# A change to a kernel

A Trainium2 kernel in raw Bass. Each change is traced through the code before it is run; then its result is given, and at the end why.

## The inputs

The reference program's inputs, by name, type and shape:

~~~text
x: float32 [4, 512, 512]
ctx_2048: float32 [4, 64, 512]
mask_BxS2_ik0: int32 [4, 64]
g_xattn: float32 [1]
g_ffn: float32 [1]
L0_xattn_Wq: float32 [512, 512]
L0_xattn_bq: float32 [512]
L0_xattn_Wk: float32 [512, 512]
L0_xattn_bk: float32 [512]
L0_xattn_Wv: float32 [512, 512]
L0_xattn_bv: float32 [512]
L0_xattn_Wo: float32 [512, 512]
L0_xattn_bo: float32 [512]
L0_xattn_ln_gamma: float32 [512]
L0_xattn_ln_beta: float32 [512]
L0_xattn_residual_scale: float32 []
L0_ffn_gate_weight: float32 [8, 512]
L0_ffn_gate_up_proj: float32 [8, 2048, 512]
L0_ffn_down_proj: float32 [8, 512, 1024]
~~~

## The kernel

This version passes the check below. Parts that the changes do not touch are left out, as marked.

~~~python
import concourse.bass as bass
from concourse import mybir
from contextlib import ExitStack
ALU = mybir.AluOpType
ACT = mybir.ActivationFunctionType
AX = mybir.AxisListType
F32 = mybir.dt.float32
F32R = mybir.dt.float32r
I32 = mybir.dt.int32
F16 = mybir.dt.float16
P = 128
H = 512
KC = H // P
NB = 4
S = 512
TT = S // P
NT = NB * TT
TOK = NB * S
T = 64
CT = (NB + 1) * T
NH, HD = 16, 32
PAIRS = NH // 2
E = 8
I = 1024
TOPK = 2
GU = 4
DH = 2
PW = 4 * 512
IC = I // P
MAXT = TOK * TOPK // P + E - 1
V_ORDER = (3, 0, 1, 2)
SLOTT = MAXT + 3
EPS = 1e-5
INV_SCALE = float(HD) ** -0.5
CLIP = 50.0 / INV_SCALE
NEG_BIG = -3.0e38
HW = H + E
LO_ROW = 32
RING = 4
def flamingo_gated_block(nc, x, ctx_t, mask, w_attn, b_cols, b_rows, gates, gate_t, w_exp, out):
    st = ExitStack()
    with st:
        def sb(name, shape, dt=F32, scope=st):
            return scope.enter_context(nc.sbuf_tensor(name, shape, dt))
        def sem(name):
            return st.enter_context(nc.semaphore(name))
        bank = [st.enter_context(nc.psum_tensor(f"bank{i}", [P, 512], F32)) for i in range(8)]
        h_dram = nc.dram_tensor("h_rows", [TOK + P, HW], F32).ap()
# ... lines 49 to 71 left out
        upper = sb("upper", [P, P], F16)
        ones = sb("ones", [P, P], F16)
        pa = ExitStack()
        o_un = sb("o_un", [P, KC, S], F32, pa)
        sc = sb("sc", [P, 2, S], F32, pa)
        ex = sb("ex", [P, 2, S], F32, pa)
        o_hi = sb("o_hi", [P, KC, S], F32R, pa)
        o_lo = sb("o_lo", [P, KC, S], F32R, pa)
        dh = sb("dh", [P, TT, H], F32, pa)
        xr = sb("xr", [P, TT, H], F32, pa)
        w_hi = sb("w_hi", [P, 2, KC, H], F32R, pa)
        w_lo = sb("w_lo", [P, 2, KC, H], F32R, pa)
        kvw = ExitStack()
        wk_hi, wk_lo, wv_hi, wv_lo = (sb(n, [P, KC, H], F32R, kvw) for n in ("wk_hi", "wk_lo", "wv_hi", "wv_lo"))
        kvw.close()
        xt_hi = sb("xt_hi", [P, KC, S], F32R, pa)
        xt_lo = sb("xt_lo", [P, KC, S], F32R, pa)
        q_hi = sb("q_hi", [P, KC, S], F32R, pa)
        q_lo = sb("q_lo", [P, KC, S], F32R, pa)
        cts = ExitStack()
        c_hi = sb("c_hi", [P, KC, CT], F32R, cts)
        c_lo = sb("c_lo", [P, KC, CT], F32R, cts)
        cts.close()
        ex_hi = sb("ex_hi", [P, RING, S], F32R, pa)
        ex_lo = sb("ex_lo", [P, RING, S], F32R, pa)
        ht = sb("ht", [P, 2, KC, P], F32, pa)
        k_all = sb("k_all", [P, KC, NB * T], F32, pa)
        crs = ExitStack()
        c_raw = sb("c_raw", [P, KC, CT], F32, crs)
        crs.close()
        v_all = sb("v_all", [P, NB + 1, H], F32, pa)
# ... lines 103 to 108 left out
        bo_two = sb("bo_two", [P, H], F32R, pa)
# ... lines 110 to 116 left out
        rows = sb("rows", [P, 4, H], F32, pa)
# ... lines 118 to 138 left out
        raw = sb("raw", [P, GU + DH, PW], F32, pe_)
# ... lines 140 to 187 left out
        def f32(ap):
            return ap.bitcast(F32)
        wload = [sem(f"attn_weights{w}_loaded") for w in range(4)]
        cload, xload, rload, crload, setup = (sem(n) for n in
            ("constants_loaded", "x_loaded", "residual_loaded", "context_loaded", "pool_setup"))
# ... lines 193 to 197 left out
        c_h, c_l, kv_mm, kv_sb, k_h, k_l, v_h, v_l = (sem(n) for n in
            ("context_hi", "context_lo", "kv_product", "kv_biased", "k_hi_placed", "k_lo_placed",
             "v_hi_placed", "v_lo_placed"))
# ... lines 201 to 211 left out
        bo_done = sem("delta_bias_split")
# ... lines 213 to 226 left out
        block = st.enter_context(nc.Block())
        def product3(eng, psum, a_hi, a_lo, b_hi, b_lo, n=KC, first=True, last=True):
            for k in range(n):
                for j, (a, b) in enumerate(((a_hi, b_hi), (a_hi, b_lo), (a_lo, b_hi))):
                    mm = eng.matmul(psum, a(k), b(k), start=(first and k == 0 and j == 0),
                                    stop=(last and k == n - 1 and j == 2))
            return mm
        weight_halves = ((wk_hi[:, :, :], wk_lo[:, :, :]), (wv_hi[:, :, :], wv_lo[:, :, :]),
                         (w_hi[:, 0, :, :], w_lo[:, 0, :, :]), (w_hi[:, 1, :, :], w_lo[:, 1, :, :]))
        def h_bank(t, tail):
            return bank[t % 2 + (4 if tail and t >= 2 else 0)]
        def v_heads(n, q, g):
            v = v_all[g * T:g * T + T, bass.ds(n + 1 - g, 1), :].rearrange("p o (m a d) -> p (o m) a d", m=KC, a=4)
            return v[:, :, 2 * q + g, :]
        def plain(eng):
            eng.wait_ge(wload[0], 16)
        @block.sync
        def _(sp):
            sp.sem_inc(x1_store, 16 * TT)
            sp.sem_inc(h_store, 16 * TT)
            sp.dma_start(c_raw[:, :, :], ctx_t).then_inc(crload, 16)
            for w in range(2):
                sp.dma_start(raw[:, w, :], w_attn[w]).then_inc(wload[w], 16)
            sp.dma_start(xs[:, :, :], x_b[0]).then_inc(xload, 16)
            for w in range(2, 4):
                sp.dma_start(raw[:, w, :], w_attn[w]).then_inc(wload[w], 16)
            def stores(n):
                for t in range(TT):
                    sp.wait_ge(x1_done, n * TT + t + 1)
                    sp.dma_start(out_rows[n * TT + t], xr[:, t, :]).then_inc(x1_store, 16)
                    sp.wait_ge(h_done, n * TT + t + 1)
                    sp.dma_start(h_rows[n * TT + t], dh[:, t, :]).then_inc(h_store, 16)
            def batch(b, back, front):
                if front:
                    sp.wait_ge(hs_done, b * TT + TT)
                    sp.dma_start(xs[:, :, :], x_b[b + 1]).then_inc(xload, 16)
                if back:
                    stores(b - 1)
                sp.wait_ge(x1_store, (b + 1) * 16 * TT)
                sp.dma_start(xr[:, :, :], x_b[b]).then_inc(rload, 16)
            batch(0, False, True)
            with sp.Fori(1, NB - 1) as b:
                batch(b, True, True)
            batch(NB - 1, True, False)
            sp.wait_ge(o_l, NT)
            sp.wait_ge(e_l, NB * PAIRS)
            for p in range(2):
                sp.dma_start(raw[:, p, :], w_exp[0, p]).then_inc(raw_in[p], 16)
            sp.wait_ge(d_mm, NT)
            for p in range(2, GU):
                sp.dma_start(raw[:, p, :], w_exp[0, p]).then_inc(raw_in[p], 16)
            stores(NB - 1)
            sp.wait_ge(x1_store, 16 * (NT + TT))
            sp.wait_ge(h_store, 16 * (NT + TT))
            sp.wait_ge(lg_done, TT + NT)
            for p in range(GU, GU + DH):
                sp.dma_start(raw[:, p, :], w_exp[0, p]).then_inc(raw_in[p], 16)
            sp.wait_ge(cw_ready, 1)
            sp.dma_start(h_cw, cw[:, :, :]).then_inc(cw_store, 16)
            sp.wait_ge(gath, 16)
            with sp.Fori(1, E) as e:
                for p in range(GU):
                    sp.wait_ge(gu_split, (e - 1) * GU + p + 1)
                    sp.dma_start(raw[:, p, :], w_exp[e, p]).then_inc(raw_in[p], 16)
                for p in range(DH):
                    sp.wait_ge(dn_split, (e - 1) * DH + p + 1)
                    sp.dma_start(raw[:, GU + p, :], w_exp[e, GU + p]).then_inc(raw_in[GU + p], 16)
        @block.vector
        def _(dve):
# ... lines 296 to 298 left out
            dve.wait_ge(c_h, 1)
            dve.tensor_tensor(c_lo[:, :, :], c_raw[:, :, :], f32(c_hi[:, :, :]), ALU.subtract).then_inc(c_l, 1)
            def split_weight(w):
                hi, lo = (a.rearrange("p k n -> p (k n)") for a in weight_halves[w])
                dve.wait_ge(w_hi_done, w + 1)
                if w == 3:
                    dve.scalar_tensor_tensor(out=lo, in0=raw[:, w, :], scalar=tg[:, 2:3], in1=f32(hi),
                                             op0=ALU.mult, op1=ALU.subtract).then_inc(w_lo_done, 1)
                else:
                    dve.tensor_tensor(lo, raw[:, w, :], f32(hi), ALU.subtract).then_inc(w_lo_done, 1)
            def ln_statistics(n, tiles=range(TT)):
                for t in tiles:
                    if t == 0:
                        dve.wait_ge(xload, (n + 1) * 16)
                    bn = dve.bn_stats(st_a[:, t, :], xs[:, t, :])
                if TT - 1 not in tiles:
                    return
                bn.then_inc(ln_stats, 1)
                plain(dve)
                dve.wait_ge(ln_stats, n + 1)
                for t in range(TT):
                    bn = dve.bn_aggr(mv_a[:, t, :], st_a[:, t, :])
                bn.then_inc(ln_mean, 1)
                dve.wait_ge(ln_mean, n + 1)
                dve.tensor_scalar(mn_a[:, :], mv_a[:, :, 0], -1.0, None, ALU.mult)
                dve.tensor_scalar(ve_a[:, :], mv_a[:, :, 1], EPS, None, ALU.add).then_inc(ln_var, 1)
            def x_low(n, k):
                dve.wait_ge(xt_h, n * KC + k + 1)
                dve.tensor_tensor(xt_lo[:, k, :], bank[k % 2][:, :], f32(xt_hi[:, k, :]),
                                  ALU.subtract).then_inc(xt_l, 1)
            def q_low(n, m):
                dve.wait_ge(q_h, n * KC + m + 1)
                dve.scalar_tensor_tensor(out=q_lo[:, m, :], in0=bank[2 + m % 2][:, :], scalar=bcol[:, 0, m:m + 1],
                                         in1=f32(q_hi[:, m, :]), op0=ALU.add, op1=ALU.subtract).then_inc(q_l, 1)
            def k_low(n):
                for g in range(4):
                    r = slice(g * HD, g * HD + HD)
                    c = slice((g % 2) * T, (g % 2) * T + T)
                    dve.wait_ge(k_h, n * 4 + g + 1)
                    dve.tensor_tensor(kbd_lo[r, :, c], k_all[r, :, bass.ds(n * T, T)], f32(kbd_hi[r, :, c]),
                                      ALU.subtract).then_inc(k_l, 1)
            def v_low(n):
                for i in range(4):
                    q, g = i // 2, i % 2
                    r = slice(g * T, g * T + T)
                    dve.wait_ge(v_h, n * 4 + i + 1)
                    dve.tensor_tensor(vbd_lo[r, :, q, 2 * q + g, :], v_heads(n, q, g),
                                      f32(vbd_hi[r, :, q, 2 * q + g, :]), ALU.subtract).then_inc(v_l, 1)
            def invert_sums(n):
                dve.wait_ge(den_c, n + 1)
                dve.reciprocal(rden[:, :], den[:, :]).then_inc(den_r, 1)
                dve.wait_ge(den_r, n + 1)
                dve.tensor_scalar(r_two[0:LO_ROW + NH, :], rden[:, :], 1.0, None, ALU.mult).then_inc(r_h, 1)
                dve.wait_ge(r_h, n + 1)
                dve.tensor_tensor(r_two[2 * LO_ROW:3 * LO_ROW + NH, :], rden[:, :], f32(r_two[0:LO_ROW + NH, :]),
                                  ALU.subtract).then_inc(r_l, 1)
            def normalise(n, m):
                dve.wait_ge(r_mm, n * KC + m + 1)
                dve.wait_ge(o_ev, n * KC + m + 1)
                dve.tensor_tensor(o_un[:, m, :], bank[m % 2][:, :], o_un[:, m, :], ALU.mult).then_inc(o_nd, 1)
            def update_and_residual(n, u, r):
                if r is not None:
# ... lines 361 to 363 left out
                    dve.scalar_tensor_tensor(out=xr[:, r, :], in0=dh[:, r, :], scalar=rs[:, r:r + 1],
                                             in1=xr[:, r, :], op0=ALU.mult, op1=ALU.add).then_inc(x1_done, 1)
                    dve.wait_ge(x1_done, n * TT + r + 1)
                    dve.bn_stats(st6h[:, r, :], xr[:, r, :]).then_inc(hstats, 1)
# ... lines 368 to 374 left out
                if r is not None:
                    dve.wait_ge(hmean, n * TT + r + 1)
                    dve.tensor_scalar(veh[:, r:r + 1], mvh[:, r, 1:2], EPS, None, ALU.add).then_inc(hvar, 1)
                if u is not None:
                    plain(dve)
                    dve.wait_ge(dstats, n * TT + u + 1)
                    dve.bn_aggr(mv[:, u, :], st6[:, u, :]).then_inc(dmean, 1)
                    dve.wait_ge(dmean, n * TT + u + 1)
                    dve.tensor_scalar(ve[:, u:u + 1], mv[:, u, 1:2], EPS, None, ALU.add).then_inc(dvar, 1)
                    dve.wait_ge(h_store, (n + 1) * 16 * TT)
                    dve.scalar_tensor_tensor(out=dh[:, u, :], in0=bank[2 + u % 2][:, :], scalar=mv[:, u, 0:1],
                                             in1=rows[:, 2, :], op0=ALU.subtract, op1=ALU.mult).then_inc(dgam, 1)
            def keep_logits(n, t):
                dve.wait_ge(lg_mm, n * TT + t + 1)
                dve.tensor_copy(logits[:, bass.ds(n * TT + t, 1), :].rearrange("p a e -> p (a e)"),
                                h_bank(t, True)[:, 0:E]).then_inc(lg_done, 1)
            def clip(b, s, first=False):
                dve.wait_ge(s_mm, b * PAIRS + s + 1)
                if not first:
                    dve.wait_ge(s_exp, b * PAIRS + s - 1)
                dve.tensor_scalar(sc[:, s % 2, :], bank[4 + s % 2][:, :], lim[:, bass.ds(b, 1)], -CLIP,
                                  ALU.min, ALU.max).then_inc(s_clip, 1)
            def batch(b, back, front):
                if back:
                    for m in range(KC):
                        normalise(b - 1, m)
                clip(b, 2)
                clip(b, 3)
                if front:
                    ln_statistics(b + 1)
                if back:
                    update_and_residual(b - 1, 0, None)
                clip(b, 4)
                clip(b, 5)
                if back:
                    update_and_residual(b - 1, 1, 0)
                    update_and_residual(b - 1, 2, 1)
                if front and back:
                    x_low(b + 1, 0)
                    x_low(b + 1, 1)
                clip(b, 6)
                clip(b, 7)
                if front:
                    if not back:
                        x_low(b + 1, 0)
                        x_low(b + 1, 1)
                    x_low(b + 1, 2)
                    x_low(b + 1, 3)
                if back:
                    update_and_residual(b - 1, 3, 2)
                    update_and_residual(b - 1, None, 3)
                if front:
                    k_low(b + 1)
                    q_low(b + 1, 0)
                invert_sums(b)
                if front:
                    q_low(b + 1, 1)
                    clip(b + 1, 0)
                    clip(b + 1, 1)
                    v_low(b + 1)
                    q_low(b + 1, 2)
                    q_low(b + 1, 3)
                if not back:
                    split_weight(3)
            split_weight(0)
            split_weight(1)
            ln_statistics(0)
            dve.wait_ge(cload, 80)
            dve.tensor_scalar(tg[:, 2:3], gsc[:, 2:3], 0.0, 0.3, ALU.max, ALU.min).then_inc(dset, 1)
            dve.tensor_scalar(lim[:, :], mask_sb[:, :], 0.5, 2.0 * CLIP, ALU.is_gt, ALU.mult).then_inc(dset, 1)
            dve.wait_ge(dset, 2)
            dve.wait_ge(gates_ready, 1)
            dve.tensor_scalar(lim[:, :], lim[:, :], -CLIP, None, ALU.add).then_inc(dset, 1)
            dve.tensor_scalar(rows[:, 1, :], rows[:, 1, :], tg[:, 2:3], None, ALU.mult).then_inc(dset, 1)
            dve.tensor_scalar(rows[:, 2:4, :], rows[:, 2:4, :], tg[:, 0:1], None, ALU.mult).then_inc(dset, 1)
            dve.wait_ge(dset, 5)
            dve.wait_ge(setup, 22)
            dve.tensor_scalar(bo_two[0:1, :], rows[0:1, 1, :], 1.0, None, ALU.mult).then_inc(bo_done, 1)
            dve.tensor_scalar(bo_two[LO_ROW:LO_ROW + 1, :], rows[LO_ROW:LO_ROW + 1, 1, :], 1.0, None,
                              ALU.mult).then_inc(bo_done, 1)
            dve.wait_ge(bo_done, 2)
            dve.tensor_tensor(bo_two[LO_ROW:LO_ROW + 1, :], rows[LO_ROW:LO_ROW + 1, 1, :],
                              f32(bo_two[LO_ROW:LO_ROW + 1, :]), ALU.subtract).then_inc(bo_done, 1)
            dve.wait_ge(kv_mm, 1)
            for h in range(2):
                dve.tensor_tensor(k_all[:, 2 * h:2 * h + 2, :], bank[6 + h][:, :].rearrange("p (k t) -> p k t", k=2),
                                  bcol[:, 1, 2 * h:2 * h + 2].unsqueeze(2).to_broadcast([P, 2, NB * T]),
                                  ALU.add).then_inc(kv_sb, 1)
            def v_bias(i, places):
                dve.wait_ge(kv_mm, i + 2)
                for place in places:
                    dve.tensor_tensor(v_all[:, place, :], bank[2 + (place - 1) % NB][:, :], rows[:, 0, :],
                                      ALU.add).then_inc(kv_sb, 1)
            v_bias(0, (NB, 0))
            x_low(0, 0)
            x_low(0, 1)
            split_weight(2)
            v_bias(1, (1,))
            x_low(0, 2)
            x_low(0, 3)
            v_bias(2, (2,))
            k_low(0)
            v_low(0)
            v_bias(3, (3,))
            q_low(0, 0)
            q_low(0, 1)
            clip(0, 0, True)
            clip(0, 1, True)
            q_low(0, 2)
            q_low(0, 3)
            batch(0, False, True)
            with dve.Fori(1, NB - 1) as b:
                batch(b, True, True)
            batch(NB - 1, True, False)
            normalise(NB - 1, 0)
            for m in range(KC):
                if m < KC - 1:
                    normalise(NB - 1, m + 1)
                dve.wait_ge(o_h, (NB - 1) * KC + m + 1)
                dve.tensor_tensor(o_lo[:, m, :], o_un[:, m, :], f32(o_hi[:, m, :]), ALU.subtract).then_inc(o_l, 1)
            for t in range(TT + 1):
                update_and_residual(NB - 1, t if t < TT else None, t - 1 if t > 0 else None)
            for t in range(TT):
                keep_logits(NB - 1, t)
            def split_lo(dst, hi, p, done):
                dve.tensor_tensor(dst.rearrange("p k n -> p (k n)"), raw[:, p, :],
                                  f32(hi.rearrange("p k n -> p (k n)")), ALU.subtract).then_inc(done, 1)
            def first_gu(p):
                dve.wait_ge(gu_hi, p + 1)
                split_lo(g_lo[:, p, :, :], g_hi[:, p, :, :], p, gu_split)
            step = [0]
            def link(ins):
                step[0] += 1
                ins.then_inc(rt, 1)
                dve.wait_ge(rt, step[0])
            def bc(ap):
                return ap.to_broadcast(NE3)
            dve.wait_ge(rt_pool, 12)
            dve.wait_ge(lg_done, TT + NT)
            def bc(ap):
                return ap.to_broadcast(NE3)
            def choose(c, lg, m):
                link(dve.tensor_reduce(m[:, :, 0], lg, AX.X, ALU.max))
                link(dve.tensor_tensor(eq[:, :, :], lg, bc(m[:, :, :]), ALU.is_equal))
                link(dve.scalar_tensor_tensor(out=tmp3[:, :, :], in0=eq[:, :, :], scalar=-float(E),
                                              in1=iota_e[:, :, :], op0=ALU.mult, op1=ALU.add))
                link(dve.tensor_reduce(i1[:, :, 0], tmp3[:, :, :], AX.X, ALU.min))
                link(dve.tensor_tensor(oh[:, c, :, :], iota_e2[:, :, :], bc(i1[:, :, :]), ALU.is_equal))
# ... lines 523 to 582 left out
            dve.tensor_tensor(gt_lo[:, :, :].rearrange("p k n -> p (k n)"), bank[6][:, :],
                              f32(gt_hi[:, :, :].rearrange("p k n -> p (k n)")), ALU.subtract).then_inc(gt_l, 1)
            first_gu(1)
            first_gu(2)
            first_gu(3)
            used = dve.value_load(n_tiles[0:1, 0:1], min_val=1, max_val=MAXT)
            with dve.Fori(0, used) as g:
# ... lines 590 to 592 left out
                def hidden_lo(p):
                    dve.wait_ge(hd_h, g * GU + p + 1)
                    dve.tensor_tensor(hd_lo[:, 2 * p:2 * p + 2, :].rearrange("p k n -> p (k n)"),
                                      bank[4 + p % 2][:, 0:256],
                                      f32(hd_hi[:, 2 * p:2 * p + 2, :].rearrange("p k n -> p (k n)")),
                                      ALU.subtract).then_inc(hd_l, 1)
                def next_lo(p):
                    dve.wait_ge(gu_hi, expert * GU + GU + p + 1)
                    split_lo(g_lo[:, p, :, :], g_hi[:, p, :, :], p, gu_split)
                def down_lo(p):
                    dve.wait_ge(dn_h, expert * DH + p + 1)
                    split_lo(dn_lo[:, p, :, :], dn_hi[:, p, :, :], GU + p, dn_split)
                with dve.If(first):
                    down_lo(0)
                for p in range(GU):
                    dve.wait_ge(silu_done, g * GU + p + 1)
                    dve.tensor_tensor(hid[:, p, :], silu[:, p, :], bank[p][:, 256:512], ALU.mult).then_inc(hid_done, 1)
                    if p >= 2:
                        hidden_lo(p - 2)
# ... lines 612 to 620 left out
                dve.tensor_tensor(gt_lo[:, :, :].rearrange("p k n -> p (k n)"), bank[6][:, :],
                                  f32(gt_hi[:, :, :].rearrange("p k n -> p (k n)")), ALU.subtract).then_inc(gt_l, 1)
                with dve.If(last):
                    next_lo(2)
                    next_lo(3)
        @block.gpsimd
        def _(pool):
            pool.memset(ident[:, :], 0.0).then_inc(setup, 1)
            pool.wait_ge(setup, 1)
            pool.affine_select(out=ident[:, :], in_=ident[:, :], compare_op=ALU.not_equal, fill=1.0,
                               base=0, pattern=[[-1, P]], channel_multiplier=1).then_inc(setup, 1)
            pool.memset(mhalf[:, :], -0.5).then_inc(setup, 1)
            for tile in (kbd_hi, kbd_lo, vbd_hi, vbd_lo, hsel, two_rows, bo_two, bsel, r_two):
                pool.memset(f32(tile[:]), 0.0).then_inc(setup, 1)
            pool.memset(ones_s[:, :, :, :], 1.0).then_inc(setup, 1)
            pool.memset(den[:, :], 1.0).then_inc(setup, 1)
# ... lines 637 to 651 left out
            def ln_inverse(n):
                pool.wait_ge(ln_var, n + 1)
                pool.tensor_tensor(rs_a[:, :], ve_a[:, :], mhalf[:, :], ALU.pow).then_inc(ln_rstd, 1)
                pool.wait_ge(ln_rstd, n + 1)
                pool.tensor_tensor(nm_a[:, :], mn_a[:, :], rs_a[:, :], ALU.mult).then_inc(ln_bias, 1)
            def o_low(n, m):
                pool.wait_ge(o_h, n * KC + m + 1)
                pool.tensor_tensor(o_lo[:, m, :], o_un[:, m, :], f32(o_hi[:, m, :]), ALU.subtract).then_inc(o_l, 1)
            def add_beta(n, t):
                pool.wait_ge(rload, (n + 1) * 16)
                pool.tensor_tensor(xr[:, t, :], xr[:, t, :], rows[:, 3, :], ALU.add).then_inc(xb_done, 1)
            def inverse_delta(n, t):
                pool.wait_ge(dvar, n * TT + t + 1)
                pool.tensor_tensor(rs[:, t:t + 1], ve[:, t:t + 1], mhalf[:, 0:1], ALU.pow).then_inc(drstd, 1)
            def inverse_h(n, t):
                pool.wait_ge(hvar, n * TT + t + 1)
                pool.tensor_tensor(rsh[:, t:t + 1], veh[:, t:t + 1], mhalf[:, 0:1], ALU.pow).then_inc(hrstd, 1)
                plain(pool)
                pool.wait_ge(hrstd, n * TT + t + 1)
                pool.tensor_scalar(nmh[:, t:t + 1], mvh[:, t, 0:1], rsh[:, t:t + 1], -1.0,
                                   ALU.mult, ALU.mult).then_inc(hbias, 1)
            def ex_low(b, s):
                pool.wait_ge(e_h, b * PAIRS + s + 1)
                pool.tensor_tensor(ex_lo[:, s % RING, :], ex[:, s % 2, :], f32(ex_hi[:, s % RING, :]),
                                   ALU.subtract).then_inc(e_l, 1)
            def batch(b, back, front):
                if back:
                    o_low(b - 1, 0)
                    o_low(b - 1, 1)
                    add_beta(b - 1, 0)
                    o_low(b - 1, 2)
                    o_low(b - 1, 3)
                    add_beta(b - 1, 1)
                ex_low(b, 2)
                ex_low(b, 3)
                if front:
                    ln_inverse(b + 1)
                if back:
                    inverse_delta(b - 1, 0)
                    add_beta(b - 1, 2)
                ex_low(b, 4)
                ex_low(b, 5)
                if back:
                    inverse_delta(b - 1, 1)
                    inverse_h(b - 1, 0)
                    add_beta(b - 1, 3)
                    inverse_delta(b - 1, 2)
                    inverse_h(b - 1, 1)
                ex_low(b, 6)
                ex_low(b, 7)
                if back:
                    inverse_delta(b - 1, 3)
                    inverse_h(b - 1, 2)
                    inverse_h(b - 1, 3)
                if front:
                    ex_low(b + 1, 0)
                    ex_low(b + 1, 1)
            pool.wait_ge(setup, 22)
            ln_inverse(0)
            def pattern(ap, pat, base_, cm):
                pool.iota(ap, pattern=pat, base=base_, channel_multiplier=cm,
                          allow_small_or_imprecise_dtypes=True).then_inc(rt_pool, 1)
# ... lines 714 to 755 left out
            def gather(rows):
                pool.indirect_dma_start(out=xg[:, 0:HW], out_offset=None, in_=h_dram[:, :],
                                        in_offset=bass.IndirectOffsetOnAxis(ap=rows, axis=0)
                                        ).then_inc(gath, 16)
# ... lines 760 to 792 left out
        def _(act):
# ... lines 794 to 797 left out
            act.dma_start(gate_w[:, :, :], gate_t).then_inc(cload, 16)
            act.dma_start(rows[:, :, :], b_rows.partition_broadcast(P)).then_inc(cload, 16)
            act.wait_ge(crload, 16)
            act.activation(c_hi[:, :, :], c_raw[:, :, :], ACT.Copy).then_inc(c_h, 1)
            def split_weight(w):
                act.wait_ge(wload[w], 16)
                hi = weight_halves[w][0].rearrange("p k n -> p (k n)")
                if w == 3:
                    act.wait_ge(dset, 1)
                    act.activation(hi, raw[:, w, :], ACT.Copy, scale=tg[:, 2:3]).then_inc(w_hi_done, 1)
                else:
                    act.activation(hi, raw[:, w, :], ACT.Copy).then_inc(w_hi_done, 1)
            def normalise_x(n, tiles=range(TT)):
                act.wait_ge(ln_bias, n + 1)
                for t in tiles:
                    act.activation(hs[:, t, :], xs[:, t, :], ACT.Identity, scale=rs_a[:, t:t + 1],
                                   bias=nm_a[:, t:t + 1]).then_inc(hs_done, 1)
            def x_high(n, chunks=range(KC)):
                for k in chunks:
                    act.wait_ge(xt_tr, n * KC + k + 1)
                    act.activation(xt_hi[:, k, :], bank[k % 2][:, :], ACT.Copy).then_inc(xt_h, 1)
            def q_high(n, m):
                act.wait_ge(q_mm, n * KC + m + 1)
                act.activation(q_hi[:, m, :], bank[2 + m % 2][:, :], ACT.Identity,
                               bias=bcol[:, 0, m:m + 1]).then_inc(q_h, 1)
            def k_high(n):
                for g in range(4):
                    r = slice(g * HD, g * HD + HD)
                    act.activation(kbd_hi[r, :, (g % 2) * T:(g % 2) * T + T], k_all[r, :, bass.ds(n * T, T)],
                                   ACT.Copy).then_inc(k_h, 1)
            def v_high(n):
                for i in range(4):
                    q, g = i // 2, i % 2
                    act.activation(vbd_hi[g * T:g * T + T, :, q, 2 * q + g, :], v_heads(n, q, g),
                                   ACT.Copy).then_inc(v_h, 1)
            def o_high(n, m):
                act.wait_ge(o_nd, n * KC + m + 1)
                act.activation(o_hi[:, m, :], o_un[:, m, :], ACT.Copy).then_inc(o_h, 1)
            def normalise_h(n, t):
                act.wait_ge(x1_done, n * TT + t + 1)
                act.wait_ge(hbias, n * TT + t + 1)
                act.activation(dh[:, t, :], xr[:, t, :], ACT.Identity, scale=rsh[:, t:t + 1],
                               bias=nmh[:, t:t + 1]).then_inc(h_done, 1)
            def h_copy(n, t, tail=False):
                act.wait_ge(h_tr, n * TT + t + 1)
                if tail and t >= 2:
                    act.wait_ge(lg_mm, n * TT + t - 1)
                act.activation(ht[:, t % 2, :, :].rearrange("p k n -> p (k n)"), h_bank(t, tail)[:, :],
                               ACT.Copy).then_inc(h_ev, 1)
            def keep_logits(n, t):
                act.wait_ge(lg_mm, n * TT + t + 1)
                act.activation(logits[:, bass.ds(n * TT + t, 1), :].rearrange("p a e -> p (a e)"),
                               h_bank(t, False)[:, 0:E], ACT.Copy).then_inc(lg_done, 1)
            def exp_and_high(b, s, first=False):
                act.wait_ge(s_clip, b * PAIRS + s + 1)
                if not first:
                    act.wait_ge(e_l, b * PAIRS + s - 1)
                act.activation(ex[:, s % 2, :], sc[:, s % 2, :], ACT.Exp, scale=INV_SCALE).then_inc(s_exp, 1)
                act.wait_ge(s_exp, b * PAIRS + s + 1)
                if not first:
                    act.wait_ge(pair_mm, b * PAIRS + s - RING + 1)
                act.activation(ex_hi[:, s % RING, :], ex[:, s % 2, :], ACT.Copy).then_inc(e_h, 1)
            def batch(b, back, front):
                def exps(s):
                    act.wait_ge(s_clip, b * PAIRS + s + 1)
                    act.wait_ge(e_l, b * PAIRS + s - 1)
                    act.activation(ex[:, s % 2, :], sc[:, s % 2, :], ACT.Exp, scale=INV_SCALE).then_inc(s_exp, 1)
                    act.wait_ge(s_exp, b * PAIRS + s + 1)
                    if s >= RING or back:
                        act.wait_ge(pair_mm, b * PAIRS + s - RING + 1)
                    act.activation(ex_hi[:, s % RING, :], ex[:, s % 2, :], ACT.Copy).then_inc(e_h, 1)
                def o_copy(m):
                    act.wait_ge(pair_mm, b * PAIRS + 2 * m + 2)
                    if back:
                        act.wait_ge(o_l, (b - 1) * KC + m + 1)
                    act.activation(o_un[:, m, :], bank[6][:, :], ACT.Copy).then_inc(o_ev, 1)
# ... lines 874 to 938 left out
                    split_weight(3)
            split_weight(0)
            split_weight(1)
            act.wait_ge(cload, 80)
            act.activation(tg[:, 0:2], gsc[:, 0:2], ACT.Tanh).then_inc(gates_ready, 1)
            normalise_x(0)
            x_high(0, range(0, 2))
            split_weight(2)
            x_high(0, range(2, KC))
            act.wait_ge(setup, 22)
            act.wait_ge(pad_store, 48)
            act.wait_ge(kv_sb, 5)
            k_high(0)
            v_high(0)
            q_high(0, 0)
            q_high(0, 1)
            exp_and_high(0, 0, True)
            exp_and_high(0, 1, True)
            q_high(0, 2)
# ... lines 958 to 964 left out
            def split_hi(dst, p, done):
                act.activation(dst.rearrange("p k n -> p (k n)"), raw[:, p, :], ACT.Copy).then_inc(done, 1)
            def first_gu(p):
                act.wait_ge(raw_in[p], 16)
                split_hi(g_hi[:, p, :, :], p, gu_hi)
# ... lines 970 to 996 left out
                def hidden_hi(p):
                    act.wait_ge(hd_tr, g * GU + p + 1)
                    act.activation(hd_hi[:, 2 * p:2 * p + 2, :].rearrange("p k n -> p (k n)"),
                                   bank[4 + p % 2][:, 0:256], ACT.Copy).then_inc(hd_h, 1)
                def next_hi(p):
                    act.wait_ge(raw_in[p], expert * 16 + 32)
                    split_hi(g_hi[:, p, :, :], p, gu_hi)
                def down_hi(p):
                    act.wait_ge(raw_in[GU + p], expert * 16 + 16)
                    split_hi(dn_hi[:, p, :, :], GU + p, dn_h)
# ... lines 1007 to 1035 left out
        def _(pe):
            pe.sem_inc(y_ready, 1)
            pe.wait_ge(setup, 22)
            def stay_busy(n, psum):
                for _ in range(n):
                    pe.transpose(psum[:, 0:P], ident[:, :], ident[:, :])
            def x_transposes(n, chunks=range(KC)):
                pe.wait_ge(hs_done, n * TT + TT)
                for k in chunks:
                    if k >= 2:
                        pe.wait_ge(xt_l, n * KC + k - 1)
                    for t in range(TT):
                        tr = pe.transpose(bank[k % 2][:, t * P:(t + 1) * P], hs[:, t, k * P:(k + 1) * P], ident[:, :])
                    tr.then_inc(xt_tr, 1)
            def q_product(n, m):
                if m == 0:
                    pe.wait_ge(xt_l, n * KC + KC)
                product3(pe, bank[2 + m % 2][:, :],
                         lambda k: w_hi[:, 0, k, m * P:(m + 1) * P], lambda k: w_lo[:, 0, k, m * P:(m + 1) * P],
                         lambda k: xt_hi[:, k, :], lambda k: xt_lo[:, k, :]).then_inc(q_mm, 1)
            def scores(b, m):
                pe.wait_ge(q_l, b * KC + m + 1)
                if m == 0:
                    pe.wait_ge(k_l, b * 4 + 4)
                else:
                    pe.wait_ge(s_clip, b * PAIRS + 2 * m)
                for j, (k_, q_) in enumerate(((kbd_hi, q_hi), (kbd_hi, q_lo), (kbd_lo, q_hi))):
                    for half in range(2):
                        r = slice(half * 64, half * 64 + 64)
                        mm = pe.matmul(bank[4 + half][:, :], k_[r, m, :], q_[r, m, :], start=(j == 0), stop=(j == 2))
                        if j == 2:
                            mm.then_inc(s_mm, 1)
            def pv(b, s, back):
                m, j = s // 2, s % 2
                pe.wait_ge(e_l, b * PAIRS + s + 1)
                if s == 0:
                    pe.wait_ge(v_l, b * 4 + 4)
                if j == 0 and (m >= 1 or back):
                    pe.wait_ge(o_ev, b * KC + m)
                if s == 0 and back:
                    pe.wait_ge(den_c, b)
                product3(pe, bank[6][:, :],
                         lambda k: vbd_hi[:, m, j, :, :].rearrange("p a d -> p (a d)"),
                         lambda k: vbd_lo[:, m, j, :, :].rearrange("p a d -> p (a d)"),
# ... lines 1080 to 1085 left out
            def spread(n, m):
                if m == 0:
                    pe.wait_ge(r_l, n + 1)
                    pe.wait_ge(lg_done, n * TT + TT)
                if m >= 2:
                    pe.wait_ge(o_nd, n * KC + m - 1)
                for half in range(2):
                    cols = slice(half * (S // 2), (half + 1) * (S // 2))
                    mm = pe.matmul(bank[m % 2][:, cols], bsel[:, half, m, :, :].rearrange("p a d -> p (a d)"), r_two[:, :],
                                   start=True, stop=True)
                mm.then_inc(r_mm, 1)
            def o_product(n, t):
                if t >= 2:
                    pe.wait_ge(dgam, n * TT + t - 1)
                for k in range(KC):
                    if t == 0:
                        pe.wait_ge(o_l, n * KC + k + 1)
                    mm = product3(pe, bank[2 + t % 2][:, :],
                                  lambda _: o_hi[:, k, t * P:(t + 1) * P], lambda _: o_lo[:, k, t * P:(t + 1) * P],
                                  lambda _: w_hi[:, 1, k, :], lambda _: w_lo[:, 1, k, :],
                                  n=1, first=(k == 0), last=False)
                pe.matmul(bank[2 + t % 2][:, :], two_rows[:, :], bo_two[:, :], start=False, stop=True).then_inc(d_mm, 1)
            def h_transposes(n, t, tail=False):
                pe.wait_ge(h_done, n * TT + t + 1)
                if t >= 2 and not tail:
                    pe.wait_ge(lg_done, n * TT + TT + t - 1)
                for k in range(KC):
                    tr = pe.transpose(h_bank(t, tail)[:, k * P:(k + 1) * P], dh[:, t, k * P:(k + 1) * P], ident[:, :])
                tr.then_inc(h_tr, 1)
            def router(n, t, tail=False):
                pe.wait_ge(h_ev, n * TT + t + 1)
                for k in range(KC):
                    mm = pe.matmul(h_bank(t, tail)[:, 0:E], ht[:, t % 2, k, :], gate_w[:, k, :],
                                   start=(k == 0), stop=(k == KC - 1))
                mm.then_inc(lg_mm, 1)
            def first_part(b):
                scores(b, 0)
                pe.wait_ge(q_l, b * KC + 1)
                q_product(b, 2)
                pe.wait_ge(q_l, b * KC + 2)
                q_product(b, 3)
            def batch(b, back, front):
                if back:
                    spread(b - 1, 0)
# ... lines 1130 to 1198 left out
            for m in range(KC):
                mm = product3(pe, bank[6 + m // 2][:, (m % 2) * NB * T:(m % 2 + 1) * NB * T],
                              lambda k: wk_hi[:, k, m * P:(m + 1) * P], lambda k: wk_lo[:, k, m * P:(m + 1) * P],
                              lambda k: c_hi[:, k, 0:NB * T], lambda k: c_lo[:, k, 0:NB * T])
            mm.then_inc(kv_mm, 1)
            pe.wait_ge(w_lo_done, 2)
            for i, n in enumerate(V_ORDER):
                two = slice(n * T, n * T + 2 * T)
                product3(pe, bank[2 + n][:, :], lambda k: c_hi[:, k, two], lambda k: c_lo[:, k, two],
                         lambda k: wv_hi[:, k, :], lambda k: wv_lo[:, k, :]).then_inc(kv_mm, 1)
                if i < 2:
                    x_transposes(0, range(2 * i, 2 * i + 2))
            pe.wait_ge(w_lo_done, 3)
            pe.wait_ge(kv_sb, 5)
            q_product(0, 0)
            pe.wait_ge(kv_sb, 6)
            q_product(0, 1)
            pe.wait_ge(kv_sb, 2 + NB + 1)
            pe.wait_ge(bo_done, 3)
            first_part(0)
            batch(0, False, True)
            with pe.Fori(1, NB - 1) as b:
                batch(b, True, True)
            batch(NB - 1, True, False)
            for m in range(KC):
# ... lines 1224 to 1252 left out
            def slot_rows(n):
                pe.wait_ge(gath, n * 16 + 16)
                for k in range(KC):
                    tr = pe.transpose(bank[6][:, k * P:(k + 1) * P], xg[:, k * P:(k + 1) * P], ident[:, :])
                tr.then_inc(gt_tr, 1)
# ... lines 1258 to 1260 left out
            with pe.Fori(0, used) as g:
                expert = pe.value_load(tile_tab[0:1, bass.ds(g, 1), 0:1].rearrange("p a b -> p (a b)"), min_val=0, max_val=E - 1)
                def hidden_t(p):
                    pe.wait_ge(hid_done, g * GU + p + 1)
                    pe.wait_ge(hd_l, g * GU + p + 1)
                    for c in range(2):
                        tr = pe.transpose(bank[4 + p % 2][:, c * P:(c + 1) * P], hid[:, p, c * P:(c + 1) * P], ident[:, :])
                    tr.then_inc(hd_tr, 1)
                def down(c):
                    if c % 2 == 0:
                        pe.wait_ge(hd_l, g * GU + c // 2 + 3)
                    if c % 4 == 0:
                        pe.wait_ge(dn_split, expert * DH + c // 4 + 1)
                    if c == 0:
                        pe.wait_ge(y_ready, g + 1)
                    mm = product3(pe, bank[7][:, :], lambda k: hd_hi[:, c, :], lambda k: hd_lo[:, c, :],
                                  lambda k: dn_hi[:, c // 4, c % 4, :], lambda k: dn_lo[:, c // 4, c % 4, :],
                                  n=1, first=(c == 0), last=(c == IC - 1))
                    if c == IC - 1:
                        mm.then_inc(y_mm, 1)
                pe.wait_ge(gt_l, g + 1)
                for p in range(GU):
                    pe.wait_ge(gu_split, expert * GU + p + 1)
                    product3(pe, bank[p][:, :], lambda k: gt_hi[:, k, :], lambda k: gt_lo[:, k, :],
                             lambda k: g_hi[:, p, k, :], lambda k: g_lo[:, p, k, :]).then_inc(gu_mm, 1)
                    if p >= 2:
                        hidden_t(p - 2)
# ... lines 1288 to 1297 left out
def kernel(x, ctx_2048, mask_BxS2_ik0, g_xattn, g_ffn, L0_xattn_Wq, L0_xattn_bq, L0_xattn_Wk, L0_xattn_bk,
# ... lines 1299 to 1303 left out
    def c(a):
        return np.ascontiguousarray(np.asarray(a))
    def by_rows(w):
        return np.asarray(w).T.reshape(-1, P, w.shape[0]).transpose(1, 0, 2)
    mask = np.tile(np.asarray(mask_BxS2_ik0).T, (2, 1))
    ctx_t = np.asarray(ctx_2048)[[0, 1, 2, 3, 0]].transpose(2, 0, 1).reshape(KC, P, CT).transpose(1, 0, 2)
    w_attn = np.stack([by_rows(w).reshape(P, KC * H) for w in (L0_xattn_Wk, L0_xattn_Wv, L0_xattn_Wq, L0_xattn_Wo)])
# ... lines 1311 to 1321 left out
    for name, a in ins.items():
        arrays[f"in_{name}"] = c(a)
        aps[name] = nc.dram_tensor(f"in_{name}", a.shape, mybir.dt.from_np(a.dtype), kind="ExternalInput").ap()
    out = nc.dram_tensor("out_rows", [TOK + P, H], F32, kind="ExternalOutput").ap()
# ... lines 1326 to 1329 left out
~~~

## The check

Each version is built for the chip and then run in the instruction-level simulator with its race detector on. The run must end, and the outputs must be finite and agree with the reference within bounds. A version can fail by a data race, a semaphore race, a deadlock, NaN or inf, wrong values, a read of memory that it has not written, or a refusal by the build. The simulator fills memory that was never written with NaN and refuses most reads of bytes that still belong to an earlier tile.

## Change 1, to the kernel above

~~~diff
--- before.py
+++ after.py
@@ -29,6 +29,7 @@
 IC = I // P
 MAXT = TOK * TOPK // P + E - 1
 V_ORDER = (3, 0, 1, 2)
+V_BANK = (2, 3, 7, 5)
 SLOTT = MAXT + 3
 EPS = 1e-5
 INV_SCALE = float(HD) ** -0.5
@@ -75,23 +76,26 @@
         o_un = sb("o_un", [P, KC, S], F32, pa)
         sc = sb("sc", [P, 2, S], F32, pa)
         ex = sb("ex", [P, 2, S], F32, pa)
+        cts = ExitStack()
+        c_hi = sb("c_hi", [P, KC, CT], F32R, cts)
+        c_lo = sb("c_lo", [P, KC, CT], F32R, cts)
+        cts.close()
         o_hi = sb("o_hi", [P, KC, S], F32R, pa)
         o_lo = sb("o_lo", [P, KC, S], F32R, pa)
+        vw = ExitStack()
+        wv_hi, wv_lo = (sb(n, [P, KC, H], F32R, vw) for n in ("wv_hi", "wv_lo"))
+        vw.close()
         dh = sb("dh", [P, TT, H], F32, pa)
         xr = sb("xr", [P, TT, H], F32, pa)
         w_hi = sb("w_hi", [P, 2, KC, H], F32R, pa)
         w_lo = sb("w_lo", [P, 2, KC, H], F32R, pa)
         kvw = ExitStack()
-        wk_hi, wk_lo, wv_hi, wv_lo = (sb(n, [P, KC, H], F32R, kvw) for n in ("wk_hi", "wk_lo", "wv_hi", "wv_lo"))
+        wk_hi, wk_lo = (sb(n, [P, KC, H], F32R, kvw) for n in ("wk_hi", "wk_lo"))
         kvw.close()
         xt_hi = sb("xt_hi", [P, KC, S], F32R, pa)
         xt_lo = sb("xt_lo", [P, KC, S], F32R, pa)
         q_hi = sb("q_hi", [P, KC, S], F32R, pa)
         q_lo = sb("q_lo", [P, KC, S], F32R, pa)
-        cts = ExitStack()
-        c_hi = sb("c_hi", [P, KC, CT], F32R, cts)
-        c_lo = sb("c_lo", [P, KC, CT], F32R, cts)
-        cts.close()
         ex_hi = sb("ex_hi", [P, RING, S], F32R, pa)
         ex_lo = sb("ex_lo", [P, RING, S], F32R, pa)
         ht = sb("ht", [P, 2, KC, P], F32, pa)
@@ -245,10 +249,9 @@
             sp.sem_inc(x1_store, 16 * TT)
             sp.sem_inc(h_store, 16 * TT)
             sp.dma_start(c_raw[:, :, :], ctx_t).then_inc(crload, 16)
-            for w in range(2):
-                sp.dma_start(raw[:, w, :], w_attn[w]).then_inc(wload[w], 16)
+            sp.dma_start(raw[:, 0, :], w_attn[0]).then_inc(wload[0], 16)
             sp.dma_start(xs[:, :, :], x_b[0]).then_inc(xload, 16)
-            for w in range(2, 4):
+            for w in range(1, 4):
                 sp.dma_start(raw[:, w, :], w_attn[w]).then_inc(wload[w], 16)
             def stores(n):
                 for t in range(TT):
@@ -263,6 +266,8 @@
                 if back:
                     stores(b - 1)
                 sp.wait_ge(x1_store, (b + 1) * 16 * TT)
+                if not back:
+                    sp.wait_ge(kv_mm, 5)
                 sp.dma_start(xr[:, :, :], x_b[b]).then_inc(rload, 16)
             batch(0, False, True)
             with sp.Fori(1, NB - 1) as b:
@@ -437,24 +442,17 @@
                 if not back:
                     split_weight(3)
             split_weight(0)
-            split_weight(1)
             ln_statistics(0)
             dve.wait_ge(cload, 80)
             dve.tensor_scalar(tg[:, 2:3], gsc[:, 2:3], 0.0, 0.3, ALU.max, ALU.min).then_inc(dset, 1)
             dve.tensor_scalar(lim[:, :], mask_sb[:, :], 0.5, 2.0 * CLIP, ALU.is_gt, ALU.mult).then_inc(dset, 1)
+            split_weight(1)
             dve.wait_ge(dset, 2)
             dve.wait_ge(gates_ready, 1)
             dve.tensor_scalar(lim[:, :], lim[:, :], -CLIP, None, ALU.add).then_inc(dset, 1)
             dve.tensor_scalar(rows[:, 1, :], rows[:, 1, :], tg[:, 2:3], None, ALU.mult).then_inc(dset, 1)
             dve.tensor_scalar(rows[:, 2:4, :], rows[:, 2:4, :], tg[:, 0:1], None, ALU.mult).then_inc(dset, 1)
             dve.wait_ge(dset, 5)
-            dve.wait_ge(setup, 22)
-            dve.tensor_scalar(bo_two[0:1, :], rows[0:1, 1, :], 1.0, None, ALU.mult).then_inc(bo_done, 1)
-            dve.tensor_scalar(bo_two[LO_ROW:LO_ROW + 1, :], rows[LO_ROW:LO_ROW + 1, 1, :], 1.0, None,
-                              ALU.mult).then_inc(bo_done, 1)
-            dve.wait_ge(bo_done, 2)
-            dve.tensor_tensor(bo_two[LO_ROW:LO_ROW + 1, :], rows[LO_ROW:LO_ROW + 1, 1, :],
-                              f32(bo_two[LO_ROW:LO_ROW + 1, :]), ALU.subtract).then_inc(bo_done, 1)
             dve.wait_ge(kv_mm, 1)
             for h in range(2):
                 dve.tensor_tensor(k_all[:, 2 * h:2 * h + 2, :], bank[6 + h][:, :].rearrange("p (k t) -> p k t", k=2),
@@ -463,25 +461,32 @@
             def v_bias(i, places):
                 dve.wait_ge(kv_mm, i + 2)
                 for place in places:
-                    dve.tensor_tensor(v_all[:, place, :], bank[2 + (place - 1) % NB][:, :], rows[:, 0, :],
+                    dve.tensor_tensor(v_all[:, place, :], bank[V_BANK[(place - 1) % NB]][:, :], rows[:, 0, :],
                                       ALU.add).then_inc(kv_sb, 1)
             v_bias(0, (NB, 0))
             x_low(0, 0)
             x_low(0, 1)
             split_weight(2)
-            v_bias(1, (1,))
             x_low(0, 2)
             x_low(0, 3)
-            v_bias(2, (2,))
+            v_bias(1, (1,))
             k_low(0)
             v_low(0)
-            v_bias(3, (3,))
+            v_bias(2, (2,))
             q_low(0, 0)
             q_low(0, 1)
             clip(0, 0, True)
             clip(0, 1, True)
+            v_bias(3, (3,))
             q_low(0, 2)
             q_low(0, 3)
+            dve.wait_ge(setup, 22)
+            dve.tensor_scalar(bo_two[0:1, :], rows[0:1, 1, :], 1.0, None, ALU.mult).then_inc(bo_done, 1)
+            dve.tensor_scalar(bo_two[LO_ROW:LO_ROW + 1, :], rows[LO_ROW:LO_ROW + 1, 1, :], 1.0, None,
+                              ALU.mult).then_inc(bo_done, 1)
+            dve.wait_ge(bo_done, 2)
+            dve.tensor_tensor(bo_two[LO_ROW:LO_ROW + 1, :], rows[LO_ROW:LO_ROW + 1, 1, :],
+                              f32(bo_two[LO_ROW:LO_ROW + 1, :]), ALU.subtract).then_inc(bo_done, 1)
             batch(0, False, True)
             with dve.Fori(1, NB - 1) as b:
                 batch(b, True, True)
@@ -942,13 +947,13 @@
             act.wait_ge(cload, 80)
             act.activation(tg[:, 0:2], gsc[:, 0:2], ACT.Tanh).then_inc(gates_ready, 1)
             normalise_x(0)
-            x_high(0, range(0, 2))
             split_weight(2)
-            x_high(0, range(2, KC))
+            x_high(0)
             act.wait_ge(setup, 22)
             act.wait_ge(pad_store, 48)
+            act.wait_ge(kv_sb, 2)
+            k_high(0)
             act.wait_ge(kv_sb, 5)
-            k_high(0)
             v_high(0)
             q_high(0, 0)
             q_high(0, 1)
@@ -1053,6 +1058,13 @@
                 product3(pe, bank[2 + m % 2][:, :],
                          lambda k: w_hi[:, 0, k, m * P:(m + 1) * P], lambda k: w_lo[:, 0, k, m * P:(m + 1) * P],
                          lambda k: xt_hi[:, k, :], lambda k: xt_lo[:, k, :]).then_inc(q_mm, 1)
+            def v_product(i):
+                n = V_ORDER[i]
+                two = slice(n * T, n * T + 2 * T)
+                if i == 3:
+                    pe.wait_ge(kv_sb, 2)
+                product3(pe, bank[V_BANK[n]][:, :], lambda k: c_hi[:, k, two], lambda k: c_lo[:, k, two],
+                         lambda k: wv_hi[:, k, :], lambda k: wv_lo[:, k, :]).then_inc(kv_mm, 1)
             def scores(b, m):
                 pe.wait_ge(q_l, b * KC + m + 1)
                 if m == 0:
@@ -1070,6 +1082,9 @@
                 pe.wait_ge(e_l, b * PAIRS + s + 1)
                 if s == 0:
                     pe.wait_ge(v_l, b * 4 + 4)
+                    if not back:
+                        pe.wait_ge(kv_sb, 2 + NB + 1)
+                        pe.wait_ge(bo_done, 3)
                 if j == 0 and (m >= 1 or back):
                     pe.wait_ge(o_ev, b * KC + m)
                 if s == 0 and back:
@@ -1120,6 +1135,7 @@
                 mm.then_inc(lg_mm, 1)
             def first_part(b):
                 scores(b, 0)
+                v_product(3)
                 pe.wait_ge(q_l, b * KC + 1)
                 q_product(b, 2)
                 pe.wait_ge(q_l, b * KC + 2)
@@ -1202,19 +1218,16 @@
                               lambda k: c_hi[:, k, 0:NB * T], lambda k: c_lo[:, k, 0:NB * T])
             mm.then_inc(kv_mm, 1)
             pe.wait_ge(w_lo_done, 2)
-            for i, n in enumerate(V_ORDER):
-                two = slice(n * T, n * T + 2 * T)
-                product3(pe, bank[2 + n][:, :], lambda k: c_hi[:, k, two], lambda k: c_lo[:, k, two],
-                         lambda k: wv_hi[:, k, :], lambda k: wv_lo[:, k, :]).then_inc(kv_mm, 1)
-                if i < 2:
-                    x_transposes(0, range(2 * i, 2 * i + 2))
+            v_product(0)
+            x_transposes(0, range(0, 2))
+            v_product(1)
+            x_transposes(0, range(2, KC))
+            v_product(2)
             pe.wait_ge(w_lo_done, 3)
             pe.wait_ge(kv_sb, 5)
             q_product(0, 0)
             pe.wait_ge(kv_sb, 6)
             q_product(0, 1)
-            pe.wait_ge(kv_sb, 2 + NB + 1)
-            pe.wait_ge(bo_done, 3)
             first_part(0)
             batch(0, False, True)
             with pe.Fori(1, NB - 1) as b:
~~~

### Trace

1. The diff in order.
- `V_BANK = (2, 3, 7, 5)`: PSUM banks of the four V products.
- Allocation: `c_hi`/`c_lo` move under `o_hi`/`o_lo`; `wv_hi`/`wv_lo` under `dh`/`xr`; `wk_*` alone stay under `xt_*`.
- `sp`: `xs` load goes ahead of weight 1; the first `xr` load waits `kv_mm` 5.
- `dve`: `split_weight(1)` later; `bo_two` split moved to just before `batch(0)`; `v_bias` uses `V_BANK` and three calls move.
- `act`: `split_weight(2)` before `x_high(0)`; `k_high(0)` after `kv_sb` 2.
- `pe`: `v_product(i)`; two waits moved into `pv`; `v_product(3)` inside `first_part`; the product loop unrolled.

2. Space. `c_hi` + `c_lo` = 2 x 4 x 320 x 4 = 10240 B, covered by `o_hi` + `o_lo` = 16384 B. `wv_*` = 2 x 8192 = 16384 B, covered by `dh` + `xr` = 16384 B. `wk_*` = 16384 B, covered by `xt_*`. The old `kvw` and `cts` were likewise wholly covered, so neither the sum nor later addresses change.

3. Can `xr` be loaded while `wv_lo` is still read? The reader is `v_product`, four calls; `kv_mm` gets 1 from the K products and 1 per V product, so 5 means the last one finished. `if not back: sp.wait_ge(kv_mm, 5)` stands before the first `xr` DMA. The writer of `wv_lo`, `split_weight(1)`, precedes it through `w_lo_done` 2. The wait protects the load.

4. `dh` over `wv_hi`: its first printed write is the DVE `scalar_tensor_tensor` into `dh[:, u, :]` in batch 1. That queue passed `v_bias(3)`, which waits `kv_mm` 3 + 2 = 5. ACT's write of `dh` waits `x1_done`, which is later still. `o_hi` over `c_hi`/`c_lo`: ACT `o_high` waits `o_nd`, signalled by DVE `normalise` after that same `v_bias(3)`; `o_lo` waits `o_h`. All V reads of `c_*` are then finished.

5. `xt_hi` over `wk_hi`: ACT writes it after `xt_tr` 1, from a transpose issued after every K product. The Trainium skill's TensorE page states that matmuls complete in program order, and a transpose is a matmul, so `wk_*` has been read. `xt_lo` waits `xt_h`. `q_*` and `ex_*` no longer lie over an early weight or context.

6. Banks. `v_product(0)`: n = 3, bank 5; (1): n = 0, bank 2; (2): n = 1, bank 3; (3): n = 2, bank 7. `v_bias`: places 4 and 0 give (place-1)%4 = 3, bank 5; place 1 bank 2; place 2 bank 3; place 3 bank 7. Each reads the bank its `kv_mm` count (2, 3, 4, 5) announces.

7. Overwrites of these banks. `kv_sb` counts: K bias 2, `v_bias(0)` 4, then 5, 6, 7. Bank 2 is rewritten by `q_product(0, 0)` after `kv_sb` 5; bank 3 by `q_product(0, 1)` after 6; bank 5 by `scores(0, 0)`, later than both, needing only 4. Bank 7 held K halves; `v_product(3)` waits `kv_sb` 2, when both are read. Bank 4 is no longer a V bank, so `scores` meets no V data there. The skill's PSUM page makes two engines in one bank and quadrant an error, so each handover needs the wait; each has one.

8. The removed `kv_sb` 7 and `bo_done` 3 waits. Both reappear in `pv` at `s == 0` when `not back`. `pv` writes bank 6, and K bias left that bank at `kv_sb` 2. Its remaining lines are left out; if they write bank 7, `kv_sb` 7 puts the `v_bias(3)` read first. `bo_two` is read by `o_product(0, t)`, which waits `o_l`; that chain runs through the pair products, hence behind `pv(0, 0)`.

9. Does the reordering deadlock? DVE: K bias; `v_bias(0)` (`kv_mm` 2); `x_low` 0, 1 (ACT `x_high` after its `split_weight(2)`, which needs only `wload[2]`); `split_weight(2)`; `x_low` 2, 3 (PE transposes chunks 2 and 3 after `xt_l` 1 and 2); `v_bias(1)` gives `kv_sb` 5. ACT has `k_high` at 2 and `v_high` at 5, so `k_low` and `v_low` proceed; `v_bias(2)` gives 6. PE meanwhile does `q_product(0, 0)` at 5 and `q_product(0, 1)` at 6. `q_low` 0 and 1 follow, then `scores(0, 0)`, the two clips, `v_product(3)`, `v_bias(3)`. `q_product(0, 2)` needs `q_l` 1, available. `bo_done` 3 follows `q_low(0, 3)`, and `pv(0, 0)` needs nothing circular. SP has all four attention weight loads and the batch 1 `xs` load issued before it waits `kv_mm` 5. No cycle.

10. Early DVE and ACT moves. `split_weight(1)` waits `w_hi_done` 2, signalled by ACT before its `cload` wait, and `ln_statistics(0)` no longer sits behind weight 1. DVE's `setup` 22 wait moved after `k_low` and `v_low`, which write memset tiles `kbd_lo`/`vbd_lo`; they wait `k_h` and `v_h`, signalled by ACT after its own `setup` 22, so the memsets come first. `bo_two` keeps the direct wait ahead of its write, and `rows[:, 1, :]` is final at `dset` 5.

11. Sources for `k_high(0)` and `v_high(0)`. `k_all` is complete at `kv_sb` 2. `v_heads(0, ...)` reads places 1 and 0, done at 5 and 4. `v_high(1)` needs place 2 (`kv_sb` 6): its place in ACT's `batch` is left out, but it rewrites `vbd_hi`, which batch 0's `pv` reads, and every `pair_mm` comes behind `pv(0, 0)`'s wait on `kv_sb` 7.

12. Is `v_product(3)` run once? `first_part` takes `b`, and the printed call is `first_part(0)`. PE's `batch` is partly left out. A call there with `b + 1` would rerun the product on `o_hi` bytes into bank 7 without protection. No printed line makes that call. The new `kv_mm` 5 wait, and the guards confined to `not back`, fit a single execution. This stays the open risk.

13. Weighing: every printed overlay, bank handover and moved wait is ordered. The riskiest new access is the `xr` DMA over `wv_lo`, closed by `sp.wait_ge(kv_mm, 5)`; next is bank 7, closed by `kv_sb` 2 and, before `pv`, `kv_sb` 7. The forecast is a pass, with the unseen part of `batch` as reservation.

Verdict before the run: it passes the check (chance of passing: 70 in 100).

### Result

The version failed with a data race.

~~~text
RaceCondition: Single-core race (core 0)
WRITE(c_hi) without proper synchronization with prior op WRITE(raw) that updates attn_weights2_loaded to 16, but this WRITE only waited on attn_weights2_loaded >= 0. The prior op is SDMA packets on HWDGE queue of SP (qSPDynamicHW) engines 0,1,2,3,4,5,6,7,8,9,10,11,12,13,14,15 (#4 on engine 0).
Prior Instruction I-58 :  SP DMACopy out=[dt.float32@raw_set+4096:[[12288, 128], [1, 2048]]] in=[dt.float32@in_w_attn_set+524288:[[2048, 128], [1, 2048]]] queue=qSPDynamicHW mode=Copy oob_is_err=True cce_op=AluOpType.bypass single_packet=False ant_dge_precooked=True  update:S[attn_weights2_loaded]+=16
Current Instruction I-1617 : ACT Activation wait:S[context_loaded]>=16 out=[dt.float32r@c_hi_set:[[1280, 128], [1, 1280]]] in=[dt.float32@c_raw_set:[[1280, 128], [1, 1280]], 0, 1, 0] func=ActivationFunctionType.Copy  update:S[context_hi]++1
~~~

## Trying a fix

I-58 loads weight 2 into `raw[:, 2, :]`, bytes 16384 to 24575 of `raw`, signalling `attn_weights2_loaded`. I-1617 writes `c_hi` after `context_loaded` only. `raw` likely starts at `o_un`; then `o_un`, `sc` and `ex` cover 16384 B and the moved `c_hi` lies on weight 2. `c_lo` crosses from weight 2 into weight 3. Waiting would not do: the loads would still overwrite live context. A repair can take 10240 B free until `kv_mm` 5, outside the first four raw slots and outside `q_*` and `ex_*`. The Wo halves `w_hi[:, 1]` and `w_lo[:, 1]` stay unwritten until `split_weight(3)`, so they can hold it, with a `kv_mm` 5 wait there. A flag also keeps `v_product(3)` to the one start-up call, should the left-out `batch` call `first_part`.

~~~diff
--- before.py
+++ after.py
@@ -77,8 +77,4 @@
         sc = sb("sc", [P, 2, S], F32, pa)
         ex = sb("ex", [P, 2, S], F32, pa)
-        cts = ExitStack()
-        c_hi = sb("c_hi", [P, KC, CT], F32R, cts)
-        c_lo = sb("c_lo", [P, KC, CT], F32R, cts)
-        cts.close()
         o_hi = sb("o_hi", [P, KC, S], F32R, pa)
         o_lo = sb("o_lo", [P, KC, S], F32R, pa)
@@ -90,4 +86,5 @@
         w_hi = sb("w_hi", [P, 2, KC, H], F32R, pa)
         w_lo = sb("w_lo", [P, 2, KC, H], F32R, pa)
+        c_hi, c_lo = w_hi[:, 1, :, 0:CT], w_lo[:, 1, :, 0:CT]
         kvw = ExitStack()
         wk_hi, wk_lo = (sb(n, [P, KC, H], F32R, kvw) for n in ("wk_hi", "wk_lo"))
@@ -810,4 +807,5 @@
                 if w == 3:
                     act.wait_ge(dset, 1)
+                    act.wait_ge(kv_mm, 5)
                     act.activation(hi, raw[:, w, :], ACT.Copy, scale=tg[:, 2:3]).then_inc(w_hi_done, 1)
                 else:
@@ -1134,7 +1132,8 @@
                                    start=(k == 0), stop=(k == KC - 1))
                 mm.then_inc(lg_mm, 1)
-            def first_part(b):
+            def first_part(b, start_up=False):
                 scores(b, 0)
-                v_product(3)
+                if start_up:
+                    v_product(3)
                 pe.wait_ge(q_l, b * KC + 1)
                 q_product(b, 2)
@@ -1229,5 +1228,5 @@
             pe.wait_ge(kv_sb, 6)
             q_product(0, 1)
-            first_part(0)
+            first_part(0, True)
             batch(0, False, True)
             with pe.Fori(1, NB - 1) as b:
~~~

Context halves no longer touch `raw`, and neither `q_*` nor `ex_*` lies over them, so the late product keeps its operands. ACT overwrites `c_hi` only after `kv_mm` 5; DVE follows through `w_hi_done` 4. No space is added. Each view is 320 of 512 columns in four rows. The remaining risks are a left-out early user of those Wo bytes, and a bank or wait in the unseen part of `batch`. A pass is likelier than not. Chance of passing: 77 in 100.

The patched version passed the check.

The run confirms that the race is gone and no other check fires; the patched version was not run on a chip. It cures the fault by giving up only the place under `o_hi` and `o_lo`. "the loads would still overwrite live context" is false where the context writes wait for the loads of weights 2 and 3: they would then destroy staged Wq and the start of staged Wo. The base of `raw` and the `start_up` flag rest on guesses; neither the flag nor the `kv_mm` wait was tested alone.

## Why change 1 failed

Two writes to the same bytes need an order between them, also when their tensors have different names; the message's own wording supplies that rule. Before the change `c_hi` and `c_lo` lay after `q_lo`, beyond the 49152 B of `raw`, so the early loads needed no order against them.

A chip would be harmed too (not run): the context halves and the Wq staging are both live, so whichever write lands second destroys the other. The DMA page of the Trainium skill gives the completion semaphore as the ordering available, and the write of `c_hi` does not wait on it.

The trace in hindsight. Steps 2 and 4 went wrong. Step 2 found `c_hi` + `c_lo` covered by `o_hi` + `o_lo`, and step 4 tested only the writers of `o_hi` and `o_lo`. Both took the buffers allocated over that place in `pa` for the only other users of those bytes. `raw`, in scope `pe_`, was not tested, although step 9 noted that SP issues all four attention weight loads early.

The printed code points to the overlay. `raw` is 6 x 8192 = 49152 B, and so is the run from `o_un` through `xr`. The tail guards match it slot by slot: `sp.wait_ge(o_l, NT)` and the `e_l` wait precede slots 0 and 1, `sp.wait_ge(d_mm, NT)` precedes slots 2 and 3, and the store waits precede slots 4 and 5.

Step 12's reservation about `v_product(3)` was not what the failing run reported. The patched version restricts that call to start-up, so its pass does not settle whether the restriction was needed.

To carry over. When a buffer moves into an overlaid scope, compare its byte range with every buffer of the other scopes on those bytes, above all a staging buffer that DMAs fill early, and not just with the buffer allocated over it.
